# A change to a kernel

A Trainium2 kernel in Tile for eight cores. Each change is traced through the code before it is run; then its result is given, and at the end why.

## The inputs

From the reference program:

~~~python
kernel_name = 'mk_prb_d1_jaxref_r8_58298f'
_drawn_inputs = setup_float32
def setup_float32(seed: int=0):
    np.random.seed(seed)
    _w = jnp.asarray
    def _L0_attn_setup():
        import jax, jax.numpy as jnp
        import numpy as np
        N_HEAD = 16
        key = jax.random.key(0)
        k1, k2, k3, k4, k5 = jax.random.split(key, 5)
        B, T, C = (8, 256, 128)
        hs = C // N_HEAD
        return {'ids': jax.random.normal(k1, (B, T, C), dtype=jnp.float32), 'qkv_w': jax.random.normal(k2, (3 * hs, C), dtype=jnp.float32) * C ** (-0.5), 'qkv_b': jax.random.normal(k3, (3 * hs,), dtype=jnp.float32) * 0.02, 'proj_w': jax.random.normal(k4, (C, C), dtype=jnp.float32) * C ** (-0.5), 'proj_b': jax.random.normal(k5, (C,), dtype=jnp.float32) * 0.02}
    _L0_attn_in = _L0_attn_setup()
    def _L0_ffn_setup():
        import jax, jax.numpy as jnp
        import numpy as np
        B, T, D, FF, E, TOP_K = (4, 256, 128, 512, 8, 2)
        key = jax.random.key(0)
        k0, k1, k2, k3 = jax.random.split(key, 4)
        x = jax.random.normal(k0, (B, T, D), dtype=jnp.float32)
        router_w = jax.random.normal(k1, (E, D), dtype=jnp.float32) * D ** (-0.5)
        w1 = jax.random.normal(k2, (E, D, FF), dtype=jnp.float32) * D ** (-0.5)
        w2 = jax.random.normal(k3, (E, FF, D), dtype=jnp.float32) * FF ** (-0.5)
        return {'x': x, 'router_w': router_w, 'w1': w1, 'w2': w2}
    _L0_ffn_in = _L0_ffn_setup()
    _d = {'L0_attn_ids': _L0_attn_in['ids'], 'L0_attn_qkv_w': _L0_attn_in['qkv_w'], 'L0_attn_qkv_b': _L0_attn_in['qkv_b'], 'L0_attn_proj_w': _L0_attn_in['proj_w'], 'L0_attn_proj_b': _L0_attn_in['proj_b'], 'L0_ffn_router_w': _L0_ffn_in['router_w'], 'L0_ffn_w1': _L0_ffn_in['w1'], 'L0_ffn_w2': _L0_ffn_in['w2']}
    _x0 = _d['L0_attn_ids']
    _d['L0_attn_ids'] = jax.random.normal(jax.random.fold_in(jax.random.key(0), 1), (16, 256, 128), dtype=_x0.dtype)
    del _x0
    return _d
def setup_float32(seed=0):
    import zlib
    import numpy as np
    out = dict(_drawn_inputs(seed))
    spreads = {}
    factors = {'L0_attn_proj_b': 198.065,
     'L0_ffn_router_w': 8.0,
     'L0_ffn_w1': 7.826,
     'L0_ffn_w2': 7.146,
     'L0_attn_qkv_b': 2.726}
    for name, (base, spread) in spreads.items():
        noise = np.random.default_rng([zlib.crc32(name.encode()), seed]).standard_normal(out[name].shape)
        drawn = base * np.exp(spread * noise) if base else spread * noise
        out[name] = jnp.asarray(drawn.astype(out[name].dtype))
    for name, factor in factors.items():
        out[name] = (out[name] * factor).astype(out[name].dtype)
    return out
def setup_inputs():
    return {k: jnp.asarray(v).astype(jnp.bfloat16) for k, v in setup_float32(0).items()}
~~~

## The kernel

This version passes the check below.

~~~python
import numpy as np
import ml_dtypes
import concourse.bass as bass
from concourse import mybir
BF = mybir.dt.bfloat16
F32 = mybir.dt.float32
ALU = mybir.AluOpType
ACTF = mybir.ActivationFunctionType
AX = mybir.AxisListType
ET = mybir.EngineType
def input_shard_spec():
    return {"L0_attn_ids": (None, ("core_a", "core_b", "hbm"), None)}
def _consts():
    P = 128
    i = np.arange(P)
    b = np.arange(16)
    c1 = np.zeros((P, 288))
    c1[:, 0:128] = np.eye(P)
    c2 = c1[:, 128:]
    c2[:, 0:16] = (i % 16)[:, None] < b[None, :]
    c2[:, 16:32] = (i % 16)[:, None] == b[None, :]
    c2[:, 32:48] = (i // 8)[:, None] == b[None, :]
    c2[:, 48:52] = (i // 32)[:, None] == np.arange(4)[None, :]
    c2[:, 64:128] = np.broadcast_to((1024.0 * np.arange(8))[:, None], (8, 8)).reshape(64)
    def blk(n):
        return i[:, None] // n == i[None, :] // n
    cb = np.concatenate([
        blk(32) & (i[:, None] <= i[None, :]),
        blk(8) & (i[:, None] < i[None, :]),
        i[:, None] >= i[None, :],
        np.broadcast_to(np.arange(1, 65), (P, 64)),
    ], axis=1)
    perm = np.zeros((P, 2, 2, P), np.float32)
    for h in range(2):
        for u in range(2):
            perm[:, h, u, :] = 2 * i[:, None] + u - 128 * h == i[None, :]
    c3 = np.zeros((8, P, 9), np.float32)
    for pid in range(8):
        c3[pid, :, 0] = i // 16 < pid
        c3[pid, :, 1:9] = np.arange(8) < pid
    return (c1.astype(ml_dtypes.bfloat16), cb.astype(ml_dtypes.bfloat16), c3,
            perm.reshape(P, 512).astype(ml_dtypes.bfloat16))
def kernel(tc, ins, outs):
    nc = tc.nc
    x, out = ins["L0_attn_ids"], outs[0]
    qkv_w, qkv_b = ins["L0_attn_qkv_w"], ins["L0_attn_qkv_b"]
    proj_w, proj_b = ins["L0_attn_proj_w"], ins["L0_attn_proj_b"]
    rw, w1, w2 = ins["L0_ffn_router_w"], ins["L0_ffn_w1"], ins["L0_ffn_w2"]
    c1_np, cb_np, c3_np, perm_np = _consts()
    perm_d = nc.inline_tensor(perm_np, name="perm_d")
    cb_d = nc.inline_tensor(cb_np, name="cb_d")
    c1_d = nc.inline_tensor(c1_np, name="c1_d")
    c3_d = nc.inline_tensor(c3_np, name="c3_d")
    with (
        tc.sbuf_pool(name="sb", bufs=1) as sb,
        tc.sbuf_pool(name="hp", bufs=6) as hp,
        tc.psum_pool(name="pu", bufs=2) as pu,
        tc.psum_pool(name="py", bufs=2) as py,
        tc.psum_pool(name="ps", bufs=1) as ps,
        tc.psum_pool(name="pm", bufs=1) as pm,
        tc.manual_schedule(engines={ET.PE, ET.Activation, ET.DVE, ET.SP, ET.Pool}),
    ):
        xs = sb.tile([128, 4, 128], BF, name="xs")
        c12 = sb.tile([128, 288], BF, name="c12")
        ident, c2 = c12[:, 0:128], c12[:, 128:288]
        cb = sb.tile([128, 448], BF, name="cb")
        perm = sb.tile([128, 2, 2, 128], BF, name="perm")
        xsd = sb.tile([128, 2, 128], BF, name="xsd")
        c3 = sb.tile([128, 9], F32, name="c3")
        wsm = sb.tile([8, 4, 128], BF, name="wsm")
        pw = sb.tile([128, 128], BF, name="pw")
        w8a = sb.tile([128, 128], BF, name="w8a")
        nc.gpsimd.memset(w8a[:], 0.0)
        qb = sb.tile([1, 24], BF, name="qb")
        w1s = sb.tile([128, 8, 512], BF, name="w1s")
        w2s = sb.tile([128, 8, 512], BF, name="w2s")
        call = sb.tile([128, 8], BF, name="call")
        sall = sb.tile([128, 8, 8], F32, name="sall")
        every = [sb.tile([64, 16, 128], BF, name=f"every{t}") for t in range(2)]
        every.append(sb.tile([128, 8, 256], BF, name="every2"))
        nc.sync.dma_start(out=xs[:].rearrange("p t c -> p (t c)"),
                          in_=x[:, :, :].rearrange("b (q t) c -> (b q) (t c)", t=4))
        nc.sync.dma_start(out=c12[:], in_=c1_d[:, :])
        pid = nc.scalar.partition_id()
        nc.scalar.dma_start(out=c3[:], in_=c3_d[bass.ds(pid, 1), :, :].rearrange("o p f -> p (o f)"))
        nc.sync.dma_start(out=wsm[:, 3, :], in_=rw[:, :])
        nc.sync.dma_start(out=wsm[:, 0:3, :], in_=qkv_w[:, :].rearrange("(g r) c -> r g c", g=3))
        def load_w1(e):
            nc.sync.dma_start(out=w1s[:, e, :], in_=w1[e, :, :])
        def load_w2(e):
            nc.sync.dma_start(out=w2s[:, e, :], in_=w2[e, :, :].rearrange("(p k) d -> p (k d)", k=4))
        load_w1(0)
        load_w1(1)
        load_w2(0)
        nc.sync.dma_start(out=qb[:], in_=qkv_b[None, :])
        load_w2(1)
        load_w1(2)
        nc.sync.dma_start(out=cb[:], in_=cb_d[:, :])
        nc.sync.dma_start(out=pw[:], in_=proj_w[:, :])
        load_w1(3)
        load_w2(2)
        nc.sync.dma_start(out=w8a[8:9, :], in_=proj_b[None, :])
        load_w2(3)
        load_w1(4)
        load_w2(4)
        nc.sync.dma_start(out=perm[:].rearrange("p h u m -> p (h u m)"), in_=perm_d[:, :])
        load_w1(5)
        load_w2(5)
        xq = x[:, :, :].rearrange("b (q t) c -> (b q) t c", t=4)
        for h in range(2):
            nc.sync.dma_start(out=xsd[:, h, :], in_=xq[64 * h:64 * h + 64, 0:2, :])
        for e in (6, 7):
            load_w1(e)
            load_w2(e)
        bdi, bd8, low, slot = cb[:, 0:128], cb[:, 128:256], cb[:, 256:384], cb[:, 384:448]
        thr = c2[:, 64:128].rearrange("p (c e) -> p c e", c=8)
        eps = sb.tile([128, 1], F32, name="eps")
        nc.vector.memset(eps[:], 1e-5)
        ones = sb.tile([128, 256], BF, name="ones")
        nc.vector.memset(ones[:], 1.0)
        junk = sb.tile([128, 1], F32, name="junk")
        nc.scalar.activation(junk[:], eps[:], ACTF.Sqrt)
        zz = sb.tile([128, 8], F32, name="zz")
        nc.vector.memset(zz[:], 0.0)
        cx = sb.tile([128, 8], BF, name="cx")
        nc.vector.memset(cx[:], 0.0)
        cum = sb.tile([128, 4, 9], F32, name="cum")
        nc.vector.memset(cum[:], 0.0)
        ohT = sb.tile([128, 512], BF, name="ohT")
        vt = sb.tile([128, 4, 128], BF, name="vt")
        kr = sb.tile([128, 512], BF, name="kr")
        w8b = sb.tile([128, 128], BF, name="w8b")
        spre = sb.tile([128, 128], BF, name="spre")
        warm = pu.tile([128, 256], F32, name="warm", tag="up")
        misc = pm.tile([128, 512], F32, name="misc")
        def warm_up(n, w=256):
            for _ in range(n):
                nc.tensor.matmul(warm[:, 0:w], ones[:, 0:128], ones[:, 0:w], start=True, stop=True)
        warm_up(9)
        cc = tc.collective(replica_groups=[list(range(8))],
                           shared_outs=[call[:], sall[:]] + [t_[:] for t_ in every], sems=6)
        with cc as cc:
            st = sb.tile([128, 4, 6], F32, name="st")
            mv = sb.tile([128, 4, 2], F32, name="mv")
            std = sb.tile([128, 2], F32, name="std")
            ve = sb.tile([128, 2], F32, name="ve")
            mhalf = sb.tile([128, 2], F32, name="mhalf")
            nc.gpsimd.memset(mhalf[:], -0.5)
            for z in (vt[:].rearrange("p t c -> p (t c)"), kr[:], w8b[:], spre[:], ohT[:]):
                nc.gpsimd.memset(z, 0.0)
            nc.gpsimd.memset(ohT[0:9, :], 1.0)
            rstd = sb.tile([128, 4], F32, name="rstd")
            xn = sb.tile([128, 4, 128], BF, name="xn")
            xnT = sb.tile([128, 512], BF, name="xnT")
            xn4 = xnT[:].rearrange("c (p t) -> c t p", t=4)
            xnd = xnT[:].rearrange("c (p t) -> c p t", t=4)[:, :, 0:2]
            xT = sb.tile([128, 512], BF, name="xT")
            wTs = sb.tile([128, 4, 8], BF, name="wTs")
            def stats(ts):
                for t in ts:
                    nc.vector.bn_stats(out=st[:, t, :], in_=xs[:, t, :])
            def aggr(ts):
                for t in ts:
                    nc.vector.bn_aggr(out=mv[:, t, :], in_=st[:, t, :])
            def norm(ts):
                for t in ts:
                    nc.vector.tensor_scalar(xn[:, t, :], xs[:, t, :], mv[:, t, 0:1], rstd[:, t:t + 1],
                                            ALU.subtract, ALU.mult)
            def xn_transpose(b):
                xnT_ps = ps.tile([128, 256], BF, name="xnT_ps", tag="ps")
                for t in range(2):
                    nc.tensor.transpose(xnT_ps[:, t * 128:(t + 1) * 128], xn[:, 2 * b + t, :], ident)
                nc.vector.tensor_copy(xn4[:, 2 * b:2 * b + 2, :], xnT_ps[:].rearrange("c (u p) -> c u p", u=2))
            L16 = sb.tile([128, 16], BF, name="L16")
            nc.gpsimd.tensor_scalar(L16[:], c2[:, 16:32], c3[:, 0:1], None, ALU.mult)
            nc.gpsimd.tensor_tensor(L16[:], L16[:], c2[:, 0:16], ALU.add)
            Ls = sb.tile([128, 16, 8], BF, name="Ls")
            nc.gpsimd.tensor_copy(Ls[:], L16[:, :, None].to_broadcast([128, 16, 8]))
            stats((0, 1))
            aggr((0, 1))
            nc.scalar.activation(std[:], mv[:, 0:2, 1], ACTF.Sqrt, bias=eps[:])
            nc.scalar.activation(junk[:], eps[:], ACTF.Gelu)
            stats((2, 3))
            warm_up(3)
            xT_ps = pu.tile([128, 512], BF, name="xT_ps", tag="up")
            for t in range(4):
                nc.tensor.transpose(xT_ps[:, t * 128:(t + 1) * 128], xs[:, t, :], ident)
            warm_up(1)
            wT_ps = py.tile([128, 4, 8], BF, name="wT_ps", tag="y")
            for g in range(4):
                nc.tensor.transpose(wT_ps[:, g, :], wsm[:, g, :], ident[0:8, 0:8])
            warm_up(1, 128)
            nc.vector.reciprocal(rstd[:, 0:2], std[:])
            aggr((2,))
            norm((0, 1))
            nc.vector.tensor_copy(wTs[:], wT_ps[:])
            nc.vector.tensor_copy(xT[:], xT_ps[:])
            xn_transpose(0)
            aggr((3,))
            nc.vector.tensor_scalar(ve[:], mv[:, 2:4, 1], 1e-5, None, ALU.add)
            nc.gpsimd.tensor_tensor(rstd[:, 2:4], ve[:], mhalf[:], ALU.pow)
            wr = sb.tile([128, 2, 128], BF, name="wr")
            nc.gpsimd.tensor_copy(wr[:].rearrange("o g (b d) -> o g b d", b=16),
                                  wTs[:, 0:2, None, :].to_broadcast([128, 2, 16, 8]))
            units = ([((0, e), (1, e)) for e in range(5)] + [((2, e), (2, e + 1)) for e in (0, 2, 4, 6)] +
                     [((0, 5), (0, 6)), ((0, 7), (1, 5)), ((1, 6), (1, 7))])
            last = len(units) - 1
            ups, hs, ys, bank = {}, {}, {}, {}
            slots = sb.tile([128, 64, 16], BF, name="slots")
            nc.gpsimd.tensor_copy(slots[:], slot[:, :, None].to_broadcast([128, 64, 16]))
            xg = [sb.tile([128, 4, 2, 64], BF, name=f"xg{j}") for j in range(2)]
            S = sb.tile([128, 64, 16], BF, name="S")
            wS = [sb.tile([128, 4, 2, 64], BF, name=f"wS{j}") for j in range(2)]
            PT = sb.tile([128, 8, 128], BF, name="PT")
            yb = [sb.tile([128, 2, 128], BF, name=f"yb{j}") for j in range(4)]
            def up(u):
                ups[u] = pu.tile([128, 1024], F32, name="up", tag="up")
                both = units[u][0][1] == units[u][1][1]
                for j, (t, e) in enumerate(units[u][:1] if both else units[u]):
                    w1v = w1s[:, e, :].rearrange("d (p k) -> d k p", k=4)
                    n = 256 if both else 128
                    if both:
                        rhs = xnd
                    elif t < 2:
                        rhs = xnd[:, 64 * t:64 * t + 64, :]
                    else:
                        rhs = xg[e // 4][:, e % 4, :, :].rearrange("d t s -> d (t s)")
                    for k in range(4):
                        o = (j * 4 + k) * n
                        nc.tensor.matmul(ups[u][:, o:o + n], w1v[:, k, :], rhs, start=True, stop=True)
            def gel(u):
                hs[u] = hp.tile([128, 1024], BF, name="h")
                p = ups.pop(u)
                if u == last:
                    nc.scalar.activation(hs[u][:, 0:512], p[:, 0:512], ACTF.Gelu)
                    nc.scalar.activation(hs[u][:, 512:1024], p[:, 512:1024], ACTF.Gelu)
                else:
                    nc.scalar.activation(hs[u][:], p[:], ACTF.Gelu)
            def down(u):
                if u % 2 == 0 or u > 3:
                    bank[0] = py.tile([128, 2, 2, 128], F32, name="y", tag="y")
                ys[u] = bank[0][:, u % 2, :, :]
                y = [ys[u][:, 0, :], ys[u][:, 1, :]]
                if u == last:
                    y2 = ps.tile([128, 128], F32, name="y2", tag="ps")
                    y[1] = y2[:]
                h = hs.pop(u)
                both = units[u][0][1] == units[u][1][1]
                for j, (t, e) in enumerate(units[u]):
                    for k in range(4):
                        o = k * 256 + j * 128 if both else (j * 4 + k) * 128
                        nc.tensor.matmul(y[j], h[:, o:o + 128], w2s[:, e, k * 128:(k + 1) * 128],
                                         start=(k == 0), stop=(k == 3))
                if units[u][0][0] < 2:
                    ys[u] = y
            acc = sb.tile([128, 2, 128], F32, name="acc")
            res = sb.tile([128, 4, 128], BF, name="res")
            W = sb.tile([128, 2, 8], F32, name="W")
            Wd = sb.tile([128, 2, 8], F32, name="Wd")
            at = sb.tile([128, 4, 128], F32, name="at")
            def accum(u):
                if units[u][0][0] == 2:
                    nc.vector.tensor_copy(yb[units[u][0][1] // 2][:], ys.pop(u))
                    return
                for (t, e), y in zip(units[u], ys.pop(u)):
                    w = Wd[:, t, e:e + 1]
                    if e == 0:
                        nc.vector.tensor_scalar(acc[:, t, :], y, w, None, ALU.mult)
                    else:
                        dst = res if e == 7 else acc
                        nc.vector.scalar_tensor_tensor(dst[:, t, :], y, w, acc[:, t, :], ALU.mult, ALU.add)
            def combine(u):
                for j, (_, e) in enumerate(units[u]):
                    for t in range(2):
                        nc.tensor.matmul(cts[t], PT[64 * t:64 * t + 64, e, :], yb[e // 2][64 * t:64 * t + 64, j, :],
                                         start=(e == 0), stop=(e == 7), skip_group_check=True)
            def send(i, t, b0, b1):
                n = 16 if t < 2 else 8
                src = res[:, t, :] if t < 2 else res[:, 2:4, :].rearrange("p u c -> p (u c)")
                dst = every[t][8 * b0:8 * b1, :, :]
                cc.remote_dma_broadcast_einops(dst, src[n * b0:n * b1, :], remote_sem=cc.sems[i],
                                               repeat="R (b i) f -> S (b R) i f", sizes={"i": n})
                cc.wait_inc(cc.sems[i], 16, acquire=[dst])
                ob = 8 * t if t < 2 else 0
                ov = out[ob + b0:ob + b1, :, :].rearrange("b (r q t) c -> (b r) q t c", r=8, t=4)
                ov = ov[:, :, 0:2, :] if t < 2 else ov[:, :, 2:4, :]
                nc.sync.dma_start(out=ov.rearrange("p q t c -> p q (t c)"),
                                  in_=dst.rearrange("p (q t) c -> p q (t c)", q=8))
            lg_ps = misc[:, 0:40].rearrange("p (t e) -> p t e", t=5)
            nc.tensor.matmul(lg_ps[:, 4, :], ones[:, 0:128], wTs[:, 3, :], start=True, stop=True)
            warm_up(1)
            for t in range(4):
                nc.tensor.matmul(lg_ps[:, t, :], xT[:, t * 128:(t + 1) * 128], wTs[:, 3, :],
                                 start=True, stop=True)
            warm_up(1, 128)
            up(0)
            up(1)
            ssum = sb.tile([128, 8], F32, name="ssum")
            nc.vector.tensor_copy(ssum[:], lg_ps[:, 4, :])
            lg = sb.tile([128, 4, 8], F32, name="lg")
            ms = sb.tile([128, 4, 8], F32, name="ms")
            nc.vector.tensor_tensor(ms[:], mv[:, :, 0:1].to_broadcast([128, 4, 8]),
                                    ssum[:, None, :].to_broadcast([128, 4, 8]), ALU.mult)
            nc.vector.tensor_tensor(lg[:], lg_ps[:, 0:4, :], ms[:], ALU.subtract)
            srt = sb.tile([128, 4, 8], F32, name="srt")
            for t in range(4):
                nc.vector.max(out=srt[:, t, :], in_=lg[:, t, :])
            dd = sb.tile([128, 4], F32, name="dd")
            nc.vector.tensor_tensor(dd[:], srt[:, :, 0], srt[:, :, 1], ALU.subtract)
            mask = sb.tile([128, 4, 8], BF, name="mask")
            nc.vector.tensor_tensor(mask[:], lg[:], srt[:, :, 1:2].to_broadcast([128, 4, 8]), ALU.is_ge)
            nc.vector.tensor_tensor(dd[:], dd[:], rstd[:], ALU.mult)
            norm((2, 3))
            filler = py.tile([128, 256], F32, name="filler", tag="y")
            def fill(n):
                for _ in range(n):
                    nc.tensor.matmul(filler[:], ones[:, 0:128], ones[:], start=True, stop=True)
            fill(3)
            cnt_ps = misc[0:16, 40:48]
            for t in range(4):
                nc.tensor.matmul(cnt_ps, c2[:, 32:48], mask[:, t, :],
                                 start=(t == 0), stop=(t == 3))
            cnt = sb.tile([16, 8], BF, name="cnt")
            nc.vector.tensor_copy(cnt[:], cnt_ps)
            cc.remote_dma_broadcast_einops(call[:], cnt[:], remote_sem=cc.sems[0], repeat="R b e -> S (R b) e")
            cc.wait_inc(cc.sems[0], 16, acquire=[call[:]])
            th = sb.tile([128, 4], F32, name="th")
            gel(0)
            nc.scalar.activation(th[:], dd[:], ACTF.Tanh, scale=0.5)
            gel(1)
            up(2)
            gel(2)
            xn_transpose(1)
            qbr = sb.tile([1, 2, 128], BF, name="qbr")
            nc.gpsimd.tensor_copy(qbr[:].rearrange("o g (b d) -> o g b d", b=16),
                                  qb[:, 0:16].rearrange("o (g d) -> o g d", g=2)[:, :, None, :]
                                  .to_broadcast([1, 2, 16, 8]))
            m1 = sb.tile([128, 4, 8], F32, name="m1")
            nc.vector.tensor_tensor(m1[:], lg[:], srt[:, :, 0:1].to_broadcast([128, 4, 8]), ALU.is_ge)
            kv4 = misc[:, 64:128].rearrange("p (t c) -> p t c", t=4)
            nc.tensor.matmul(kv4, ones[0:1, 0:128], qb[:, None, 8:24].to_broadcast([1, 4, 16]),
                             start=True, stop=False, skip_group_check=True)
            for t in range(4):
                nc.tensor.matmul(kv4[:, t, :], xnT[:, t * 128:(t + 1) * 128], wTs[:, 1:3, :],
                                 start=False, stop=(t == 3), skip_group_check=True)
            for g in range(2):
                nc.tensor.matmul(misc[:, 128 + g:129 + g], qbr[:, g, :], ones[0:1, 0:1], start=True, stop=True,
                                 skip_group_check=True)
            k_ps = ps.tile([128, 512], F32, name="k_ps", tag="ps")
            nc.tensor.matmul(k_ps[:], wr[:, 1, :], xnT[:], start=True, stop=True)
            up(3)
            nc.vector.scalar_tensor_tensor(m1[:], m1[:], 2.0, mask[:], ALU.mult, ALU.subtract)
            nc.vector.tensor_copy(vt[:, :, 0:8], kv4[:, :, 8:16])
            kx = sb.tile([128, 4, 4, 8], BF, name="kx")
            nc.vector.tensor_tensor(kx[:], kv4[:, :, None, 0:8].to_broadcast([128, 4, 4, 8]),
                                    c2[:, None, 48:52, None].to_broadcast([128, 4, 4, 8]), ALU.mult)
            qkb = sb.tile([128, 2], F32, name="qkb")
            nc.vector.tensor_copy(qkb[:], misc[:, 128:130])
            nc.scalar.activation(kr[0:8, :], k_ps[0:8, :], ACTF.Identity, bias=qkb[0:8, 1:2])
            gel(3)
            st_ps = misc[:, 136:144]
            for t in range(4):
                nc.tensor.matmul(st_ps[32 * t:32 * t + 32, :], kx[:, t, :, :], vt[:, t, 0:8],
                                 start=True, stop=True)
            wt = sb.tile([128, 4, 8], F32, name="wt")
            nc.vector.scalar_tensor_tensor(wt[:], m1[:], 0.5, th[:, :, None].to_broadcast([128, 4, 8]),
                                           ALU.mult, ALU.mult)
            nc.vector.scalar_tensor_tensor(wt[:], mask[:], 0.5, wt[:], ALU.mult, ALU.add)
            nc.vector.tensor_tensor_scan(cx[:, 1:8], call[:, 0:7], zz[:, 0:7], 0.0, ALU.add, ALU.add)
            pos_ps = misc[:, 144:176].rearrange("p (t e) -> p t e", t=4)
            def pos_mm(t0, t1, lhsT, rhs, start=False):
                if len(rhs.shape) == 2:
                    rhs = rhs[:, None, :].to_broadcast([128, t1 - t0, 8])
                nc.tensor.matmul(pos_ps[:, t0:t1, :], lhsT, rhs, start=start, stop=False, skip_group_check=True)
            for t in range(4):
                pos_mm(0, 4, bd8, mask[:, t, :], t == 0)
            for t in range(3):
                pos_mm(t + 1, 4, ident, mask[:, t, :])
            pos_mm(0, 4, Ls[:].rearrange("p b i -> p (b i)"), call[:])
            nc.tensor.matmul(pos_ps, ones[:, 0:128], cx[:, None, :].to_broadcast([128, 4, 8]),
                             start=False, stop=True, skip_group_check=True)
            with nc.allow_low_precision("bf16 weights feed a bf16 matmul"):
                nc.vector.reduce_sum(w8b[:, 0:8], pw[:].rearrange("c (h d) -> c d h", d=8), axis=AX.X)
            stt = sb.tile([128, 8], F32, name="stt")
            nc.vector.tensor_copy(stt[:], st_ps)
            cc.remote_dma_broadcast_einops(sall[:], stt[:], remote_sem=cc.sems[1], repeat="R p f -> S p R f")
            cc.wait_inc(cc.sems[1], 16, acquire=[sall[:]])
            ge = [sb.tile([128, 2, 8, 8], F32, name=f"ge{j}") for j in range(2)]
            for t in (2, 0):
                nc.vector.tensor_tensor(ge[t // 2][:], pos_ps[:, t:t + 2, None, :].to_broadcast([128, 2, 8, 8]),
                                        thr[:, None, :, :].to_broadcast([128, 2, 8, 8]), ALU.is_ge)
            for t in (2, 0):
                nc.vector.tensor_tensor(ge[t // 2][:], ge[t // 2][:],
                                        wt[:, t:t + 2, None, :].to_broadcast([128, 2, 8, 8]), ALU.mult)
            for t in (2, 0):
                nc.vector.reduce_sum(cum[:, t:t + 2, 0:8], ge[t // 2][:], axis=AX.X)
            Wb = sb.tile([128, 2, 8], BF, name="Wb")
            nc.vector.tensor_tensor(W[:], cum[:, 2:4, 0:8], cum[:, 2:4, 1:9], ALU.subtract)
            nc.vector.tensor_tensor(Wb[:], cum[:, 0:2, 0:8], cum[:, 0:2, 1:9], ALU.subtract)
            cm = sb.tile([128, 8, 2], BF, name="cm")
            nc.vector.tensor_scalar(cm[:], W[:].rearrange("p t c -> p c t"), 0.0, None, ALU.is_gt)
            down(0)
            up(4)
            q_ps = ps.tile([128, 512], F32, name="q_ps", tag="ps")
            nc.tensor.matmul(q_ps[:], wr[:, 0, :], xnT[:], start=True, stop=True)
            rk_ps = misc[:, 192:208]
            nc.tensor.matmul(rk_ps, low, cm[:].rearrange("p c t -> p (c t)"), start=True, stop=True)
            wd_ps = misc[:, 176:192].rearrange("p (h e) -> p h e", h=2)
            for h in range(2):
                for u in range(2):
                    nc.tensor.matmul(wd_ps[:, h, :], perm[:, h, u, :], Wb[:, u, :], start=(u == 0), stop=(u == 1))
            down(1)
            qr = sb.tile([128, 512], BF, name="qr")
            nc.scalar.activation(qr[:], q_ps[:], ACTF.Identity, bias=qkb[:, 0:1])
            qx = sb.tile([128, 512], BF, name="qx")
            nc.gpsimd.tensor_tensor(qx[:].rearrange("p (b i) -> p b i", b=16),
                                    qr[:].rearrange("p (b i) -> p b i", b=16),
                                    c2[:, 32:48, None].to_broadcast([128, 16, 32]), ALU.mult)
            gel(4)
            rv = sb.tile([128, 16], BF, name="rv")
            nc.vector.tensor_tensor(rv[:], rk_ps, cm[:].rearrange("p c t -> p (c t)"), ALU.mult)
            nc.vector.tensor_tensor(S[:], slots[:], rv[:, None, :].to_broadcast([128, 64, 16]), ALU.is_equal)
            Sv = S[:].rearrange("p s (c t) -> p c t s", t=2)
            for j in range(2):
                nc.gpsimd.tensor_tensor(wS[j][:], Sv[:, 4 * j:4 * j + 4, :, :],
                                        W[:, :, 4 * j:4 * j + 4].rearrange("p t c -> p c t")[:, :, :, None]
                                        .to_broadcast([128, 4, 2, 64]), ALU.mult)
            nc.vector.tensor_copy(Wd[:], wd_ps)
            y0 = ys.pop(0)
            for t in range(2):
                nc.scalar.activation(acc[:, t, :], y0[t], ACTF.Copy, scale=Wd[:, t, 0:1])
            sm = sb.tile([128, 8, 8], F32, name="sm")
            nc.vector.tensor_tensor(sm[:], sall[:], c3[:, 1:9, None].to_broadcast([128, 8, 8]), ALU.mult)
            with nc.allow_low_precision("bf16 state feeds a bf16 matmul"):
                nc.vector.reduce_sum(spre[:, 0:8], sm[:].rearrange("p r v -> p v r"), axis=AX.X)
            accum(1)
            down(2)
            xg_ps = pu.tile([128, 8, 2, 64], F32, name="xg_ps", tag="up")
            for c in (0, 4):
                for t in range(2):
                    nc.tensor.matmul(xg_ps[:, c:c + 4, t, :], xn[:, 2 + t, :], Sv[:, c:c + 4, t, :],
                                     start=True, stop=True, skip_group_check=True)
            for j in range(2):
                nc.scalar.copy(xg[j][:], xg_ps[:, 4 * j:4 * j + 4, :, :])
            wei_ps = ps.tile([128, 4, 128], F32, name="wei_ps", tag="ps")
            for t in range(4):
                nc.tensor.matmul(wei_ps[:, t, :], kr[:, t * 128:(t + 1) * 128], qr[:, t * 128:(t + 1) * 128],
                                 start=True, stop=True)
            down(3)
            wei = sb.tile([128, 4, 128], BF, name="wei")
            nc.vector.tensor_tensor(wei[:], wei_ps[:], bdi[:, None, :].to_broadcast([128, 4, 128]), ALU.mult)
            down(4)
            up(5)
            gel(5)
            accum(2)
            w8_ps = ps.tile([128, 128], BF, name="w8_ps", tag="ps")
            nc.tensor.transpose(w8_ps[:], w8b[:], ident)
            nc.vector.tensor_copy(w8a[0:8, :], w8_ps[0:8, :])
            accum(3)
            accum(4)
            oh_ps = ps.tile([128, 512], F32, name="oh_ps", tag="ps")
            nc.tensor.matmul(oh_ps[:], spre[:], qx[:], start=True, stop=False, skip_group_check=True)
            for t in range(4):
                nc.tensor.matmul(oh_ps[:, t * 128:(t + 1) * 128], vt[:, t, :], wei[:, t, :],
                                 start=False, stop=(t == 3), skip_group_check=True)
            oh_ps = oh_ps[0:8, :]
            oh3 = oh_ps.rearrange("v (p t) -> v p t", t=4)
            nc.scalar.copy(ohT[0:8, 0:256].rearrange("v (p u) -> v p u", u=2), oh3[:, :, 0:2])
            nc.scalar.copy(ohT[0:8, 256:512].rearrange("v (u p) -> v u p", u=2),
                           oh3[:, :, 2:4].rearrange("v p u -> v u p"))
            up(6)
            gel(6)
            down(5)
            accum(5)
            at_ps = ps.tile([128, 4, 128], F32, name="at_ps", tag="ps")
            for t in range(4):
                nc.tensor.matmul(at_ps[:, t, :], ohT[:, t * 128:(t + 1) * 128], w8a[:], start=True, stop=True)
            nc.vector.tensor_tensor(at[:, 0:2, :], at_ps[:, 0:2, :], xsd[:], ALU.add)
            nc.vector.tensor_tensor(at[:, 2:4, :], at_ps[:, 2:4, :], xs[:, 2:4, :], ALU.add)
            up(7)
            gel(7)
            down(6)
            accum(6)
            pt_ps = ps.tile([128, 8, 128], BF, name="pt_ps", tag="ps")
            for c in range(8):
                nc.tensor.transpose(pt_ps[:, c, :], wS[c // 4][:, c % 4, :, :].rearrange("p t s -> p (t s)"), ident)
            up(8)
            gel(8)
            nc.vector.tensor_copy(PT[:], pt_ps[:])
            down(7)
            accum(7)
            nc.vector.tensor_tensor(acc[:], acc[:], at[:, 0:2, :], ALU.add)
            up(9)
            gel(9)
            down(8)
            accum(8)
            up(10)
            gel(10)
            ct_ps = ps.tile([128, 128], F32, name="ct_ps", tag="ps")
            cts = [ct_ps[:], misc[:, 384:512]]
            for u in range(5, 9):
                combine(u)
            for t in range(2):
                nc.vector.tensor_tensor(res[:, 2 + t, :], cts[t], at[:, 2 + t, :], ALU.add)
            send(2, 2, 0, 16)
            down(9)
            accum(9)
            up(11)
            gel(11)
            down(10)
            accum(10)
            send(3, 0, 0, 8)
            down(11)
            accum(11)
            send(4, 1, 0, 4)
            send(5, 1, 4, 8)
~~~

## The check

Each version is built for the chip and then run in the instruction-level simulator with its race detector on. The run must end, and the outputs must be finite and agree with the reference within bounds. A version can fail by a data race, a semaphore race, a deadlock, NaN or inf, wrong values, a read of memory that it has not written, or a refusal by the build. The simulator fills memory that was never written with NaN and refuses most reads of bytes that still belong to an earlier tile. Tile gives a tile its slot at its first write; tiles of one tag take their slots in the order in which the code first writes them, while other ready work may be reordered; a deadlock over slots is found when the kernel is built.

## Change 1, to the kernel above

~~~diff
--- before.py
+++ after.py
@@ -429,10 +429,14 @@
             y0 = ys.pop(0)
             for t in range(2):
                 nc.scalar.activation(acc[:, t, :], y0[t], ACTF.Copy, scale=Wd[:, t, 0:1])
+            most = sb.tile([1, 1], F32, name="most")
+            nc.vector.reduce_max(most[:], rk_ps[0:1, :], axis=AX.X)
+            over = sb.tile([1, 1], mybir.dt.int32, name="over")
             sm = sb.tile([128, 8, 8], F32, name="sm")
             nc.vector.tensor_tensor(sm[:], sall[:], c3[:, 1:9, None].to_broadcast([128, 8, 8]), ALU.mult)
             with nc.allow_low_precision("bf16 state feeds a bf16 matmul"):
                 nc.vector.reduce_sum(spre[:, 0:8], sm[:].rearrange("p r v -> p v r"), axis=AX.X)
+            nc.vector.tensor_scalar(over[:], most[:], 30.0, None, ALU.is_gt)
             accum(1)
             down(2)
             xg_ps = pu.tile([128, 8, 2, 64], F32, name="xg_ps", tag="up")
@@ -477,6 +481,25 @@
                 nc.tensor.matmul(at_ps[:, t, :], ohT[:, t * 128:(t + 1) * 128], w8a[:], start=True, stop=True)
             nc.vector.tensor_tensor(at[:, 0:2, :], at_ps[:, 0:2, :], xsd[:], ALU.add)
             nc.vector.tensor_tensor(at[:, 2:4, :], at_ps[:, 2:4, :], xs[:, 2:4, :], ALU.add)
+            full = nc.values_load(over[0:1, 0:1], engines=[ET.PE, ET.Activation, ET.DVE], min_val=0, max_val=1,
+                                  skip_runtime_bounds_check_because="over is 0 or 1")
+            fh = sb.tile([128, 4, 128], BF, name="fh")
+            with tc.If(full > 0):
+                f_ps = ps.tile([128, 4, 128], F32, name="f_ps", tag="ps")
+                fy = misc[:, 384:512]
+                for t in range(2):
+                    for e in range(8):
+                        w1v = w1s[:, e, :].rearrange("d (p k) -> d k p", k=4)
+                        for k in range(4):
+                            nc.tensor.matmul(f_ps[:, k, :], w1v[:, k, :], xn4[:, 2 + t, :], start=True, stop=True)
+                        nc.scalar.activation(fh[:], f_ps[:], ACTF.Gelu)
+                        for k in range(4):
+                            nc.tensor.matmul(fy, fh[:, k, :], w2s[:, e, k * 128:(k + 1) * 128],
+                                             start=(k == 0), stop=(k == 3))
+                        nc.vector.scalar_tensor_tensor(at[:, 2 + t, :], fy, W[:, t, e:e + 1], at[:, 2 + t, :],
+                                                       ALU.mult, ALU.add)
+                for j in range(2):
+                    nc.vector.memset(wS[j][:], 0.0)
             up(7)
             gel(7)
             down(6)
~~~

### Trace

1. Hunk by hunk.
- Hunk 1 adds `most` [1,1] F32, `over` [1,1] int32, a DVE `reduce_max` over `rk_ps[0:1, :]` (bank of `misc`, columns 192:208), and a DVE compare with 30.0 placed after the `spre` reduction.
- Hunk 2 adds `values_load` of `over` on PE, Activation and DVE, a tile `fh` [128,4,128] BF, and a `tc.If` block. The block touches `f_ps` (tag "ps", one buffer), `misc[:, 384:512]`, `xnT` through `xn4`, `w1s`, `w2s`, `W`, `at`, and `wS[0..1]`. It sits between the `at` additions and `up(7)`.

2. What does partition 0 of `rk_ps` hold? `low` is `i[:, None] >= i[None, :]`, used as the stationary operand, so output row m sums `cm` rows k >= m. Row 0 sums all 128 partitions, hence `most` is the largest number of tokens in any of the 16 (c, t) columns. It is written by `nc.tensor.matmul(rk_ps, low, cm...)` well before. Between that write and the new read, PE also writes `wd_ps` in the same bank; Tile orders two engines on one bank within a tensor. One PSUM input, SBUF output, fp32: legal on VectorE. A maximum rounds nothing.

3. Is `over` good as a register value? `tensor_scalar(over[:], most[:], 30.0, None, ALU.is_gt)` writes 0 or 1 converted to int32, within `min_val=0, max_val=1`. Its input `most` was written by the same engine some instructions earlier. The Trainium skill warns that two DVE instructions with no wait may read a stale [P,1] value; here Tile places the semaphores, and two other DVE instructions lie between. The loads on three engines depend on a tracked SBUF tile.

4. Which way does the branch go? `W` column c collects the selections whose expert-sorted position lies in [1024c, 1024(c+1)), since `thr` is 1024*c and `cum` differences are taken. Over 16*256 tokens with two choices there are 8192 positions, so each bucket holds 1024, spread over 8 cores and 4 tiles: about 32 per (c, t), a little less where one token's two choices fall in one bucket. The maximum of 16 such counts is very likely above 30, so the block very probably runs on every core. It therefore has to be right in itself, and the skipped side must also be sound.

5. Are the block's operands right? First trip, t=0, e=0: `w1v[:, k, :]` is [128 d, 128 p], the same view as in `up`. The moving operand `xn4[:, 2, :]` is [128 c, 128 p] with step 4, that is columns 4p+2 of `xnT`, written by `xn_transpose(1)` as `xn4[:, 2:4, :]`. Output `f_ps[:, k, :]` is 128 fp32 columns; four of them fill 2 KiB, one bank. Each matmul has `start=True, stop=True`, and a later start clears bits only, not data, so all four blocks survive for the Gelu.

6. Second half of that trip: `fh[:, k, :]` [ff rows, tokens] is stationary and `w2s[:, e, 128k:128k+128]` is moving; the hidden index 4p+k agrees with the `(p k)` loading of `w2s`, as in `down`. `fy` is [tokens, d]. The sum over k has start at k=0 and stop at k=3, with nothing else written to `misc` in between. Does the start at k=0 cut an open group in `misc`? `kv4`, `pos_ps`, `rk_ps` and `wd_ps` groups are all ended, and their readers (`vt`, `kx`, `ge`, `rv`, `most`, `Wd`) come earlier in the text. No open group is hit.

7. Token order of the accumulation: `at[:, 2:4, :]` comes from `ohT[:, 256:512]` stored as `(u p)`, plus `xs[:, 2:4, :]`; so row p of `at[:, 2+t]` is token 4p+2+t, which is the order of `fy` and of `W[:, t, e]`. `W` is taken from `cum[:, 2:4, ...]` and is not rewritten. The scalar_tensor_tensor reads one PSUM tensor, one SBUF tensor and an fp32 [128,1] scalar, all from partition 0. Legal.

8. Middle trip, t=0, e=4, and last, t=1, e=7: the same `f_ps`, `fh` and `fy` are reused. PE's new write of `f_ps` must wait for Activation's previous read; Activation's write of `fh` for PE's previous reads; PE's k=0 write of `fy` for the DVE read. Each is a WAR through a Tile-tracked tile, so Tile emits the waits; the two PSUM banks never have two engines at once. `w1s` and `w2s` for e=6, 7 may still be arriving; those loads are on SP's queue, were issued at the beginning, and depend on nothing in this block, so PE only waits.

9. Is the result counted twice? After the block, `combine` adds `PT` times `yb`. `nc.vector.memset(wS[j][:], 0.0)` for both j precedes the `pt_ps` transposes in the text, so `PT` becomes zero and `cts` is zero provided `yb` is finite. `yb` comes from `xg`, which is `xn` selected by 0/1 masks, then Gelu and matmuls: finite. So `res[:, 2+t, :]` is the dense sum plus attention plus input, once. With the branch skipped, `wS` keeps Pool's values and nothing doubles.

10. Slot question on tag "ps": order of first writes is `at_ps`, `f_ps`, `pt_ps`. `at_ps` is last read by the two DVE additions, which stand before the DVE's branch; PE's first `f_ps` write can wait for them. `pt_ps` then waits for the last Gelu read, which lies ahead of `gel(7)` on Activation. No cycle appears. `misc[:, 384:512]` is next written by `combine` with start at e=0, after DVE's last read of `fy`.

11. Do the engines in the block match the loaded ones? tensor, scalar and vector only; no Pool, SP, or remote transfer inside, so cores taking different sides do not unbalance `cc.sems`. How Tile carries the Pool-to-PE dependence of `wS` across a skipped block is not visible in the printed lines; step 4 makes that side unlikely. Space: `fh` adds 1 KiB per partition, and the listed tiles are far below the limit.

12. Weighing. No fault follows from the printed lines. The riskiest new access is the conditional overwrite of `wS` and `at` ahead of `pt_ps` and `res`; it is closed by the memset of `wS[j]` standing before the transposes, with Tile's waits. A residual doubt is control flow inside manual scheduling and a collective. The forecast is a pass, with correct values from the dense path.

Verdict before the run: it passes the check (chance of passing: 71 in 100).

### Result

The version passed the check.

## Why change 1 passed

A near version deadlocked:

~~~text
concourse.bass_interp.DeadlockException: Deadlock detected!
Tile fh_551 (needed by I-549, BassTileConditionalBlock from kernel.py::486) is waiting for a slot of tag 'h' of pool 'hp' (bufs=6); only 1 of that tag's slots is held (by h_525), but this control-flow block can't start until as many are free as its body uses.
If the tiles on a line above must be live at the same time, raise bufs= for their tag or give some of them another tag.
Core 0, ins I-761, InstMatmult from kernel.py::230 deadlocked waiting for instruction I-549, BassTileConditionalBlock from kernel.py::486 to start in instruction I-761
[cut]
~~~

From that version to this one:

~~~diff
--- before.py
+++ after.py
@@ -230,5 +230,5 @@
                         nc.tensor.matmul(ups[u][:, o:o + n], w1v[:, k, :], rhs, start=True, stop=True)
             def gel(u):
-                hs[u] = hp.tile([128, 1024], BF, name="h", tag="h")
+                hs[u] = hp.tile([128, 1024], BF, name="h")
                 p = ups.pop(u)
                 if u == last:
@@ -484,10 +484,10 @@
             full = nc.values_load(over[0:1, 0:1], engines=[ET.PE, ET.Activation, ET.DVE], min_val=0, max_val=1,
                                   skip_runtime_bounds_check_because="over is 0 or 1")
+            fh = sb.tile([128, 4, 128], BF, name="fh")
             with tc.If(full > 0):
+                f_ps = ps.tile([128, 4, 128], F32, name="f_ps", tag="ps")
+                fy = misc[:, 384:512]
                 for t in range(2):
                     for e in range(8):
-                        f_ps = pu.tile([128, 4, 128], F32, name="f_ps", tag="up")
-                        fh = hp.tile([128, 4, 128], BF, name="fh", tag="h")
-                        fy = py.tile([128, 128], F32, name="fy", tag="y")
                         w1v = w1s[:, e, :].rearrange("d (p k) -> d k p", k=4)
                         for k in range(4):
@@ -495,7 +495,7 @@
                         nc.scalar.activation(fh[:], f_ps[:], ACTF.Gelu)
                         for k in range(4):
-                            nc.tensor.matmul(fy[:], fh[:, k, :], w2s[:, e, k * 128:(k + 1) * 128],
+                            nc.tensor.matmul(fy, fh[:, k, :], w2s[:, e, k * 128:(k + 1) * 128],
                                              start=(k == 0), stop=(k == 3))
-                        nc.vector.scalar_tensor_tensor(at[:, 2 + t, :], fy[:], W[:, t, e:e + 1], at[:, 2 + t, :],
+                        nc.vector.scalar_tensor_tensor(at[:, 2 + t, :], fy, W[:, t, e:e + 1], at[:, 2 + t, :],
                                                        ALU.mult, ALU.add)
                 for j in range(2):
~~~

The easiest place to break was the slot demand of the conditional block. The message states the rule: the "control-flow block can't start until as many are free as its body uses". In the near version the body allocates `fh` with tag "h" once per trip, 2 × 8 = 16 tiles, from a pool with `bufs=6`. It does the same with `f_ps` on tag "up" and `fy` on tag "y", two buffers each. Only one "h" slot was held, by `h_525`, and the block still could not start; the matmul in `up` then waited on it for ever.

Here `fh = sb.tile([128, 4, 128], BF, name="fh")` stands before `with tc.If(full > 0):`, and `fy = misc[:, 384:512]` is a view of an older tile. The only tile made in the body is `f_ps`, once, before the loops, from tag "ps" with one buffer. One slot of tag "ps" is needed; `at_ps` frees it after its two DVE reads, which precede the block, and `pt_ps` comes after it.

Where the block runs, values hold because `W` multiplies the dense expert output, and `nc.vector.memset(wS[j][:], 0.0)` removes the gathered path before the `pt_ps` transposes.

On a chip. No chip run of this version is shown, and a pass in the simulator leaves that open.

The trace in hindsight. The forecast was right. Step 10 decided it: one `f_ps` on tag "ps", between `at_ps` and `pt_ps`. It did not state the block's rule as the message has it, that it "can't start until as many are free as its body uses", nor that making `fh` and `f_ps` once and using `misc` keep the demand at one a tag.

Step 3's "two other DVE instructions lie between" stands: `reduce_max` and the compare have `sm`'s multiply and the `spre` reduction between them, which is two. Step 4's mean also stands: 8192 / 8 / 32 = 32. 

Step 4's "very probably runs" is an estimate; the pass does not show which side ran. Step 11 left the `wS` dependence across a skipped block to unseen lines. The pass settles the doubt about control flow within manual scheduling for these inputs and the side that each core took; whether the skipped side ran is not shown.

To carry over. When a `tc.If` block is added, count per tag the tiles its body uses, loops unrolled: where that count reaches the tag's `bufs`, one slot held by a tile that the block does not use, as by `h_525` in the near version, keeps the block from starting; allocating scratch once ahead of the loops keeps that count small.
